# A change to a kernel

A Trainium2 kernel in Tile for eight cores. Each change is traced through the code before it is run; then its result is given, and at the end why.

## The inputs

From the reference program:

~~~python
kernel_name = 'mk_seq_preln_d1_jaxref_r8_ea5418'
~~~

The reference program's inputs, by name, type and shape, before any split over the cores:

~~~text
L0_attn_x: bfloat16 [2, 1024, 256]
L0_attn_W_K: bfloat16 [16, 128, 256]
L0_attn_W_Q: bfloat16 [16, 128, 256]
L0_attn_W_V: bfloat16 [16, 128, 256]
L0_attn_W_O: bfloat16 [256, 2048]
L0_ffn_router_weight: bfloat16 [32, 256]
L0_ffn_e_score_correction_bias: bfloat16 [32]
L0_ffn_gate_proj: bfloat16 [32, 128, 256]
L0_ffn_up_proj: bfloat16 [32, 128, 256]
L0_ffn_down_proj: bfloat16 [32, 256, 128]
L0_ffn_shared_gate: bfloat16 [256, 256]
L0_ffn_shared_up: bfloat16 [256, 256]
L0_ffn_shared_down: bfloat16 [256, 256]
~~~

## The kernel

This version passes the check below.

~~~python
import concourse.bass as bass
from concourse import mybir
from concourse.masks import make_identity
from contextlib import ExitStack
BF = mybir.dt.bfloat16
F32 = mybir.dt.float32
FH = mybir.dt.float16
ALU = mybir.AluOpType
ACTF = mybir.ActivationFunctionType
AX = mybir.AxisListType
ENG = mybir.EngineType
RG = [list(range(8))]
SCALE = 128 ** -0.5
SHIFT = -3.0
def input_shard_spec():
    return {}
def kernel(tc, ins, outs):
    nc = tc.nc
    x = ins["L0_attn_x"].rearrange("b t d -> (b t) d")
    out = outs[0].rearrange("b t d -> (b t) d")
    wq = ins["L0_attn_W_Q"].rearrange("h i d -> (h i) d")
    wk = ins["L0_attn_W_K"].rearrange("h i d -> (h i) d")
    wv = ins["L0_attn_W_V"].rearrange("h i d -> (h i) d")
    wo = ins["L0_attn_W_O"]
    rw = ins["L0_ffn_router_weight"]
    rb = ins["L0_ffn_e_score_correction_bias"]
    wg = ins["L0_ffn_gate_proj"].rearrange("e i d -> (e i) d")
    wu = ins["L0_ffn_up_proj"].rearrange("e i d -> (e i) d")
    wd = ins["L0_ffn_down_proj"].rearrange("e h i -> (e h) i")
    sg, su, sd = ins["L0_ffn_shared_gate"], ins["L0_ffn_shared_up"], ins["L0_ffn_shared_down"]
    V, A, G, PE = nc.vector, nc.scalar, nc.gpsimd, nc.tensor
    pid = nc.sync.partition_id()
    with ExitStack() as ctx:
        cp = ctx.enter_context(tc.sbuf_pool(name="cp", bufs=1))
        w2 = ctx.enter_context(tc.sbuf_pool(name="w2", bufs=2))
        hp = ctx.enter_context(tc.sbuf_pool(name="hp", bufs=4))
        dr = ctx.enter_context(tc.tile_pool(name="dr", bufs=1, space=bass.MemoryType.DRAM))
        pS = ctx.enter_context(tc.psum_pool(name="pS", bufs=3))
        pZ = ctx.enter_context(tc.psum_pool(name="pZ", bufs=3))
        pM = ctx.enter_context(tc.psum_pool(name="pM", bufs=2))
        ctx.enter_context(tc.manual_schedule(engines={ENG.PE, ENG.Activation, ENG.DVE, ENG.Pool, ENG.SP}))
        xs = []
        for c in range(4):
            t = cp.tile([128, 4, 256], BF, name=f"x{c}")
            A.dma_start(out=t[:], in_=x[c * 512:(c + 1) * 512, :].rearrange("(j p) d -> p j d", p=128))
            xs.append(t)
        def loadT(name, src, rows, cols):
            t = cp.tile([128, cols // 128, rows], BF, name=name)
            nc.sync.dma_start_transpose(out=t[:], in_=src)
            return t
        wqT = loadT("wqT", wq[bass.ds(pid * 256, 256), :], 256, 256)
        wkT = loadT("wkT", wk[bass.ds(pid * 256, 256), :], 256, 256)
        wvT = loadT("wvT", wv[bass.ds(pid * 256, 256), :], 256, 256)
        woT = loadT("woT", wo[:, bass.ds(pid * 256, 256)], 256, 256)
        mine = cp.tile([128, 3072], BF, name="mine")
        nc.sync.dma_start_transpose(out=mine[:, 0:1024].rearrange("p (a r) -> p a r", a=2), in_=wg[bass.ds(pid * 512, 512), :])
        nc.sync.dma_start_transpose(out=mine[:, 1024:2048].rearrange("p (a r) -> p a r", a=2), in_=wu[bass.ds(pid * 512, 512), :])
        nc.sync.dma_start_transpose(out=mine[:, 2048:3072].rearrange("p (a r) -> p a r", a=1), in_=wd[bass.ds(pid * 1024, 1024), :])
        xo = cp.tile([128, 2, 256], BF, name="xo")
        xv = x.rearrange("(T cc rp) d -> cc rp T d", T=2, cc=2)
        for cc in range(2):
            nc.sync.dma_start(out=xo[cc * 64:(cc + 1) * 64, :, :], in_=xv[cc][bass.ds(pid * 64, 64), :, :])
        bias = cp.tile([128, 32], BF, name="bias")
        nc.sync.dma_start(out=bias[:], in_=rb.rearrange("(o e) -> o e", o=1).broadcast_to([128, 32]))
        shn = []
        for nm, src in (("sgn", sg), ("sun", su), ("sdn", sd)):
            t = cp.tile([128, 2, 256], BF, name=nm)
            A.dma_start(out=t[:], in_=src.rearrange("(a p) d -> p a d", p=128))
            shn.append(t)
        rwn = cp.tile([32, 256], BF, name="rwn")
        A.dma_start(out=rwn[:], in_=rw[:, :])
        identh = cp.tile([128, 128], FH, name="identh")
        make_identity(nc, identh[:])
        mhalf = cp.tile([128, 4], F32, name="mhalf")
        G.memset(mhalf[:], -0.5)
        shift = cp.tile([128, 1], F32, name="shift")
        G.memset(shift[:], SHIFT)
        ident = cp.tile([128, 128], BF, name="ident")
        make_identity(nc, ident[:])
        vx = []
        for c in range(4):
            t = cp.tile([128, 4, 2, 129], FH, name=f"vx{c}")
            G.memset(t[:, :, :, 128:129], 1.0)
            vx.append(t)
        identf = cp.tile([128, 128], F32, name="identf")
        tri = cp.tile([128, 8, 8], F32, name="tri")
        rwf = cp.tile([128, 2, 32], F32, name="rwf")
        biasf = cp.tile([128, 32], F32, name="biasf")
        rall = cp.tile([128, 32], F32, name="rall")
        def late_consts():
            make_identity(nc, identf[:])
            G.memset(tri[:], 1.0)
            G.affine_select(out=tri[:], in_=tri[:], compare_op=ALU.is_gt, fill=0.0, base=0,
                            pattern=[[1, 8], [-1, 8]], channel_multiplier=0)
            G.tensor_copy(biasf[:], bias[:])
        xT = [cp.tile([128, 2, 512], FH, name=f"xT{c}") for c in range(4)]
        qT = [cp.tile([128, 2, 512], FH, name=f"qT{c}") for c in range(4)]
        kT = [cp.tile([128, 2, 512], FH, name=f"kT{c}") for c in range(4)]
        lnst = {}
        def ln_stats(c):
            st = w2.tile([128, 4, 6], F32, name="st")
            mv = w2.tile([128, 4, 2], F32, name="mv")
            ve = w2.tile([128, 4], F32, name="ve")
            rs = w2.tile([128, 4], F32, name="rs")
            for j in range(4):
                V.bn_stats(out=st[:, j, :], in_=xs[c][:, j, :])
            for j in range(4):
                V.bn_aggr(out=mv[:, j, :], in_=st[:, j, :])
            V.tensor_scalar_add(ve[:], mv[:, :, 1], 1e-5)
            G.tensor_tensor(out=rs[:], in0=ve[:], in1=mhalf[:], op=ALU.pow)
            lnst[c] = (mv, rs)
        def ln_apply(c):
            mv, rs = lnst[c]
            xn = w2.tile([128, 4, 256], FH, name="xn")
            for j in range(4):
                V.tensor_scalar(out=xn[:, j, :], in0=xs[c][:, j, :], scalar1=mv[:, j, 0:1], scalar2=rs[:, j:j + 1],
                                op0=ALU.subtract, op1=ALU.mult)
            p = pM.tile([128, 2, 512], FH, name="m")
            for j in range(4):
                for kb in range(2):
                    PE.transpose(p[:, kb, j * 128:(j + 1) * 128], xn[:, j, kb * 128:(kb + 1) * 128], identh[:])
            V.tensor_copy(xT[c][:], p[:])
        def qkv_unit(c, u):
            p = pS.tile([128, 512], F32, name="S")
            if u < 4:
                w, dst = ((wqT, qT), (wkT, kT))[u // 2]
                h = u % 2
                for kb in range(2):
                    PE.matmul(p[:], lhsT=w[:, kb, h * 128:(h + 1) * 128], rhs=xT[c][:, kb, :], start=kb == 0, stop=kb == 1)
                A.copy(dst[c][:, h, :], p[:])
            else:
                for jj in range(2):
                    j = (u - 4) * 2 + jj
                    for kb in range(2):
                        PE.matmul(p[:, jj * 256:(jj + 1) * 256], lhsT=xT[c][:, kb, j * 128:(j + 1) * 128], rhs=wvT[:, kb, :],
                                  start=kb == 0, stop=kb == 1)
                V.tensor_copy(vx[c][:, (u - 4) * 2:(u - 3) * 2, :, 0:128], p[:].rearrange("p (j h e) -> p j h e", j=2, h=2))
        shT = []
        def shared_T(i):
            p = pM.tile([128, 2, 256], BF, name="m")
            for a in range(2):
                for kb in range(2):
                    PE.transpose(p[:, kb, a * 128:(a + 1) * 128], shn[i][:, a, kb * 128:(kb + 1) * 128], ident[:])
            t = cp.tile([128, 2, 256], BF, name=f"shT{i}")
            A.copy(t[:], p[:])
            shT.append(t)
        def router_T():
            p = pM.tile([128, 2, 32], BF, name="m")
            for kb in range(2):
                PE.transpose(p[:, kb, :], rwn[:, kb * 128:(kb + 1) * 128], ident[0:32, 0:32])
            A.copy(rwf[:], p[:])
        def s_step(c, h, u):
            s = pS.tile([128, 512], F32, name="S")
            e = hp.tile([128, 512], FH, name="P")
            P = []
            off = 0
            if u < 0:
                kbs = [(c - 1, u + 4)]
            else:
                kbs = [(c, 0)] if u == 0 else [(c, 1)] if u == 1 else [(c, 2), (c, 3)]
            for kc, kb in kbs:
                q0 = kb if kc == c else 0
                n = 512 - q0 * 128
                PE.matmul(s[:, off:off + n], lhsT=kT[kc][:, h, kb * 128:(kb + 1) * 128], rhs=qT[c][:, h, q0 * 128:],
                          start=True, stop=True)
                P.append((e, off, kc, kb, q0))
                off += n
            A.activation(out=e[:, 0:off], in_=s[:, 0:off], func=ACTF.Exp, scale=SCALE, bias=shift[:])
            if u == 2:
                dv = e[:, 0:512].rearrange("p (a b) -> p a b", a=2)[:, :, 0:128]
                G.affine_select(out=dv, in_=dv, compare_op=ALU.is_ge, fill=0.0, base=0,
                                pattern=[[0, 2], [1, 128]], channel_multiplier=-1)
            elif u >= 0:
                dv = e[:, 0:128]
                G.affine_select(out=dv, in_=dv, compare_op=ALU.is_ge, fill=0.0, base=0,
                                pattern=[[1, 128]], channel_multiplier=-1)
            return P
        zst = {}
        def av_step(c, h, P):
            for e, off, kc, kb, q0 in P:
                for qt in range(q0, 4):
                    b = qt // 2
                    first = (c, h, b) not in zst
                    if first:
                        zst[(c, h, b)] = pZ.tile([128, 2, 129], F32, name="z")
                    z = zst[(c, h, b)]
                    PE.matmul(z[:, qt % 2, :], lhsT=e[:, off + (qt - q0) * 128:off + (qt - q0 + 1) * 128],
                              rhs=vx[kc][:, kb, h, :], start=first, stop=(kc == c and kb == qt), skip_group_check=True)
        zsb = {}
        def z_evac(c, h, b):
            z = zst.pop((c, h, b))
            i = (c * 2 + h) * 4 + b * 2
            r = rall[:, i:i + 2].unsqueeze(2)
            V.reciprocal(r, z[:, :, 128:129])
            zs = w2.tile([128, 2, 128], FH, name=f"zs{b}")
            V.tensor_tensor(out=zs[:], in0=z[:, :, 0:128], in1=r.to_broadcast([128, 2, 128]), op=ALU.mult)
            zsb[(c, h, b)] = zs
        zTs = {}
        def z_tr(c, h):
            p = pM.tile([128, 512], FH, name="m")
            for qt in range(4):
                PE.transpose(p[:, qt * 128:(qt + 1) * 128], zsb[(c, h, qt // 2)][:, qt % 2, :], identh[:])
            zT = w2.tile([128, 512], FH, name=f"zT{h}")
            V.tensor_copy(zT[:], p[:])
            zTs[(c, h)] = zT
        parts = [cp.tile([128, 4, 256], FH, name=f"part{c}") for c in range(4)]
        def oproj(c, hf):
            p = pS.tile([128, 512], F32, name="S")
            for q in range(2):
                qt = hf * 2 + q
                for h in range(2):
                    PE.matmul(p[:, q * 256:(q + 1) * 256], lhsT=zTs[(c, h)][:].rearrange("p (a f) -> p f a", f=4)[:, qt, :],
                              rhs=woT[:, h, :], start=h == 0, stop=h == 1)
            V.tensor_copy(parts[c][:, hf * 2:hf * 2 + 2, :].rearrange("p a b -> p (a b)"), p[:])
        res = [cp.tile([128, 256], FH, name=f"res{T}") for T in range(2)]
        def reduce_chunk(c):
            part = parts[c]
            dst = res[c // 2][(c % 2) * 64:(c % 2) * 64 + 64, :]
            with tc.collective(replica_groups=RG, shared_outs=[dst], shared_ins=[part[:]], sems=1, stream=f"r{c}") as cc_:
                (recv,) = cc_.sems
                inc = cc_.remote_dma_broadcast_einops(dst, part[:], remote_sem=recv, reduce="R (S t) j d -> S (t j) d",
                                                      op=ALU.add)
                cc_.wait_inc(recv, inc, acquire=[dst], acquire_for_writing=[part[:]])
        info = [{}, {}]
        def route_a(T):
            x1 = cp.tile([128, 256], F32, name=f"x1_{T}")
            V.tensor_tensor(out=x1[:], in0=res[T][:], in1=xo[:, T, :], op=ALU.add)
            st = w2.tile([128, 6], F32, name="st2")
            mv = w2.tile([128, 2], F32, name="mv2")
            ve = w2.tile([128, 1], F32, name="ve2")
            rs = w2.tile([128, 1], F32, name="rs2")
            V.bn_stats(out=st[:], in_=x1[:])
            V.bn_aggr(out=mv[:], in_=st[:])
            V.tensor_scalar_add(ve[:], mv[:, 1:2], 1e-5)
            G.tensor_tensor(out=rs[:], in0=ve[:], in1=mhalf[:, 0:1], op=ALU.pow)
            xn = w2.tile([128, 256], F32, name="xn2")
            V.tensor_scalar(out=xn[:], in0=x1[:], scalar1=mv[:, 0:1], scalar2=rs[:], op0=ALU.subtract, op1=ALU.mult)
            info[T].update(x1=x1, xn=xn)
        def route_b(T):
            xn = info[T]["xn"]
            p = pM.tile([128, 2, 128], F32, name="m")
            for kb in range(2):
                PE.transpose(p[:, kb, :], xn[:, kb * 128:(kb + 1) * 128], identf[:])
            xnf = w2.tile([128, 2, 128], F32, name="xnf")
            xnb = cp.tile([128, 2, 128], BF, name=f"xnb{T}")
            V.tensor_copy(xnf[:], p[:])
            V.tensor_copy(xnb[:], p[:])
            info[T].update(xnf=xnf, xnb=xnb)
        def route_c(T):
            xnf = info[T]["xnf"]
            lg = pM.tile([128, 32], F32, name="m")
            for kb in range(2):
                PE.matmul(lg[:], lhsT=xnf[:, kb, :], rhs=rwf[:, kb, :], start=kb == 0, stop=kb == 1)
            en = w2.tile([128, 32], F32, name="en")
            A.activation(out=en[:], in_=lg[:], func=ACTF.Exp, scale=-1.0)
            info[T].update(en=en)
        def route_d(T):
            en = info[T]["en"]
            den = w2.tile([128, 32], F32, name="den")
            V.tensor_scalar_add(den[:], en[:], 1.0)
            sc = w2.tile([128, 32], F32, name="sc")
            V.reciprocal(sc[:], den[:])
            sb = w2.tile([128, 32], F32, name="sb")
            V.tensor_tensor(out=sb[:], in0=sc[:], in1=biasf[:], op=ALU.add)
            s4 = sb[:].rearrange("p (g a b) -> p g a b", g=8, a=2)
            mx = w2.tile([128, 8, 2], F32, name="mx")
            sm = w2.tile([128, 8, 2], F32, name="sm")
            V.tensor_tensor(out=mx[:], in0=s4[:, :, :, 0], in1=s4[:, :, :, 1], op=ALU.max)
            V.tensor_tensor(out=sm[:], in0=s4[:, :, :, 0], in1=s4[:, :, :, 1], op=ALU.add)
            g1 = w2.tile([128, 8], F32, name="g1")
            g2 = w2.tile([128, 8], F32, name="g2")
            gs = w2.tile([128, 8], F32, name="gs")
            V.tensor_tensor(out=g1[:], in0=mx[:, :, 0], in1=mx[:, :, 1], op=ALU.add)
            V.tensor_tensor(out=g2[:], in0=sm[:, :, 0], in1=sm[:, :, 1], op=ALU.max)
            V.tensor_tensor(out=gs[:], in0=g1[:], in1=g2[:], op=ALU.max)
            ga = w2.tile([128, 8, 8], F32, name="ga")
            gb = w2.tile([128, 8, 8], F32, name="gb")
            gi = gs[:].unsqueeze(2).to_broadcast([128, 8, 8])
            gj = gs[:].unsqueeze(1).to_broadcast([128, 8, 8])
            V.tensor_tensor(out=ga[:], in0=gj, in1=gi, op=ALU.is_gt)
            V.tensor_tensor(out=gb[:], in0=gj, in1=gi, op=ALU.is_equal)
            V.tensor_tensor(out=gb[:], in0=gb[:], in1=tri[:], op=ALU.mult)
            V.tensor_tensor(out=ga[:], in0=ga[:], in1=gb[:], op=ALU.add)
            rk = w2.tile([128, 8], F32, name="rk")
            V.tensor_reduce(out=rk[:], in_=ga[:], axis=AX.X, op=ALU.add)
            gm = w2.tile([128, 8], F32, name="gm")
            V.tensor_scalar(out=gm[:], in0=rk[:], scalar1=3.5, scalar2=None, op0=ALU.is_lt)
            ms = w2.tile([128, 8, 4], F32, name="ms")
            V.tensor_tensor(out=ms[:], in0=sb[:].rearrange("p (g e) -> p g e", g=8),
                            in1=gm[:].unsqueeze(2).to_broadcast([128, 8, 4]), op=ALU.mult)
            msf = ms[:].rearrange("p g e -> p (g e)")
            V.tensor_scalar_add(msf, msf, 0.0)
            m8 = w2.tile([128, 8], F32, name="m8")
            V.max(out=m8[:], in_=msf)
            mr = w2.tile([128, 32], F32, name="mr")
            V.match_replace(out=mr[:], in_to_replace=m8[:], in_values=msf, imm_value=-3e38)
            w = w2.tile([128, 32], F32, name="w")
            V.tensor_scalar(out=w[:], in0=mr[:], scalar1=-2e38, scalar2=None, op0=ALU.is_lt)
            V.tensor_tensor(out=w[:], in0=w[:], in1=sc[:], op=ALU.mult)
            ws = w2.tile([128, 1], F32, name="ws")
            V.tensor_reduce(out=ws[:], in_=w[:], axis=AX.X, op=ALU.add)
            V.tensor_scalar_add(ws[:], ws[:], 1e-20)
            V.reciprocal(ws[:], ws[:])
            cb = w2.tile([128, 32], BF, name="cb")
            V.tensor_scalar(out=cb[:], in0=w[:], scalar1=ws[:], scalar2=2.5, op0=ALU.mult, op1=ALU.mult)
            info[T].update(cb=cb)
        def route_e(T):
            pt = pM.tile([32, 128], BF, name="m")
            PE.transpose(pt[:], info[T]["cb"][:], ident[:])
            ct = w2.tile([32, 128], BF, name="ct")
            V.tensor_copy(ct[:], pt[:])
            cd = dr.tile([1, 4096], BF, name=f"cd{T}")
            nc.sync.dma_start(out=cd[:].rearrange("o (e t) -> (o e) t", e=32), in_=ct[:])
            cB = cp.tile([128, 32, 128], BF, name=f"cB{T}")
            nc.sync.dma_start(out=cB[:].rearrange("p e t -> p (e t)"), in_=cd[:].broadcast_to([128, 4096]))
            info[T].update(cB=cB)
        ylive = {}
        def gu_step(T, R):
            ne = 2 if R is None else 4
            n = ne * 128
            xnb = info[T]["xnb"]
            g = pS.tile([128, 512], F32, name="S")
            u = pZ.tile([128, 512], F32, name="z")
            for dst, si, base in ((g, 0, 0), (u, 1, 1024)):
                for e in range(ne):
                    for kb in range(2):
                        lw = shT[si][:, kb, e * 128:(e + 1) * 128] if R is None else \
                            gall[:, R, base + kb * 512 + e * 128:base + kb * 512 + (e + 1) * 128]
                        PE.matmul(dst[:, e * 128:(e + 1) * 128], lhsT=lw, rhs=xnb[:, kb, :], start=kb == 0, stop=kb == 1)
            s = hp.tile([128, 512], BF, name="s")
            A.activation(out=s[:, 0:n], in_=g[:, 0:n], func=ACTF.Silu)
            hh = hp.tile([128, 512], BF, name="hh")
            V.tensor_tensor(out=hh[:, 0:n], in0=s[:, 0:n], in1=u[:, 0:n], op=ALU.mult)
            if R is not None:
                hc = hp.tile([128, 512], BF, name="hc")
                V.tensor_tensor(out=hc[:], in0=hh[:], in1=info[T]["cB"][:, R * 4:(R + 1) * 4, :].rearrange("p e t -> p (e t)"), op=ALU.mult)
                hh = hc
            return hh
        def down_step(T, R, hh, first, last):
            ne = 2 if R is None else 4
            if first:
                ylive[T] = pZ.tile([128, 256], F32, name="z")
            y = ylive[T]
            for e in range(ne):
                rhs = shT[2][:, e, :] if R is None else gall[:, R, 2048 + e * 256:2048 + (e + 1) * 256]
                PE.matmul(y[:], lhsT=hh[:, e * 128:(e + 1) * 128], rhs=rhs, start=first and e == 0, stop=last and e == ne - 1)
        def finish(T):
            o = w2.tile([128, 256], BF, name="o")
            V.tensor_tensor(out=o[:], in0=ylive[T][:], in1=info[T]["x1"][:], op=ALU.add)
            oall = cp.tile([128, 8, 256], BF, name=f"oall{T}")
            with tc.collective(replica_groups=RG, shared_outs=[oall[:]], sems=1, stream=f"o{T}") as cc_:
                (recv,) = cc_.sems
                inc = cc_.remote_dma_broadcast_einops(oall[:], o[:], remote_sem=recv, repeat="R p f -> S p R f")
                cc_.wait_inc(recv, inc, acquire=[oall[:]])
            ov = out.rearrange("(T cc R p) d -> T cc p R d", T=2, cc=2, R=8)
            for cc in range(2):
                eng = nc.sync if cc == 0 else A
                eng.dma_start(out=ov[T, cc], in_=oall[cc * 64:(cc + 1) * 64, :, :])
        ln_stats(0)
        ln_apply(0)
        ln_stats(1)
        ln_apply(1)
        for u in (0, 2, 1, 3, 4, 5):
            qkv_unit(0, u)
        for i in range(3):
            shared_T(i)
        router_T()
        gall = cp.tile([128, 8, 3072], BF, name="gall")
        with tc.collective(replica_groups=RG, shared_outs=[gall[:]], sems=1, stream="w") as cc_:
            (recv,) = cc_.sems
            inc = cc_.remote_dma_broadcast_einops(gall[:], mine[:], remote_sem=recv, repeat="R p f -> S p R f")
            cc_.wait_inc(recv, inc, acquire=[gall[:]])
        late_consts()
        steps = []
        for c in range(4):
            for h in range(2):
                for u in ([-4, -3, -2, -1] if c % 2 else []) + [0, 1, 2]:
                    steps.append((c, h, u))
        first_of = {c: min(i for i, s in enumerate(steps) if s[0] == c) for c in range(4)}
        due = {}
        def at(i, fn):
            due.setdefault(i, []).append(fn)
        order = (0, 2, 1, 3, 4, 5)
        for n, u in enumerate(order):
            at(n, lambda u=u: qkv_unit(1, u))
        at(first_of[1] + 0, lambda: ln_stats(2))
        at(first_of[1] + 2, lambda: ln_apply(2))
        for n, u in enumerate(order):
            at(first_of[1] + 4 + n, lambda u=u: qkv_unit(2, u))
        at(first_of[1] + 8, lambda: ln_stats(3))
        at(first_of[1] + 11, lambda: ln_apply(3))
        for n, u in enumerate(order):
            at(first_of[2] + n, lambda u=u: qkv_unit(3, u))
        f3 = first_of[3]
        at(f3 + 2, lambda: route_a(0))
        at(f3 + 4, lambda: route_b(0))
        at(f3 + 5, lambda: route_c(0))
        at(f3 + 6, lambda: route_d(0))
        at(f3 + 8, lambda: route_e(0))
        for c in range(4):
            for h in range(2):
                last = max(i for i, s in enumerate(steps) if s[:2] == (c, h))
                at(last + 1, lambda c=c, h=h: z_evac(c, h, 0))
                at(last + 2, lambda c=c, h=h: z_evac(c, h, 1))
                fin = c == 3 and h == 1
                at(last + (3 if fin else 4), lambda c=c, h=h: z_tr(c, h))
                if h == 1:
                    at(last + (4 if fin else 5), lambda c=c: oproj(c, 0))
                    at(last + (4 if fin else 6), lambda c=c: oproj(c, 1))
                    at(last + (5 if fin else 8), lambda c=c: reduce_chunk(c))
        n = len(steps)
        ffn = []
        for T in range(2):
            for R in [None] + list(range(8)):
                ffn.append((T, R))
        LOOK = 2
        Ps, hhs = {}, {}
        total = n + 2
        i = 0
        nf = len(ffn)
        f0 = n - 0
        at(f0 + 6, lambda: route_a(1))
        at(f0 + 7, lambda: route_b(1))
        at(f0 + 7, lambda: route_c(1))
        at(f0 + 8, lambda: route_d(1))
        at(f0 + 8, lambda: route_e(1))
        for i in range(max(n + 2, f0 + nf + LOOK)):
            if i < n:
                Ps[i] = s_step(*steps[i])
            j = i - f0
            if 0 <= j < nf:
                hhs[j] = gu_step(*ffn[j])
            if 0 <= i - 2 < n:
                c, h, u = steps[i - 2]
                av_step(c, h, Ps.pop(i - 2))
            if 0 <= j - LOOK < nf:
                T, R = ffn[j - LOOK]
                down_step(T, R, hhs.pop(j - LOOK), R is None, R == 7)
                if R == 7:
                    finish(T)
            for fn in due.pop(i, []):
                fn()
        assert not due, due
~~~

## The check

Each version is built for the chip and then run in the instruction-level simulator with its race detector on. The run must end, and the outputs must be finite and agree with the reference within bounds. A version can fail by a data race, a semaphore race, a deadlock, NaN or inf, wrong values, a read of memory that it has not written, or a refusal by the build. The simulator fills memory that was never written with NaN and refuses most reads of bytes that still belong to an earlier tile. Tile gives a tile its slot at its first write; tiles of one tag take their slots in the order in which the code first writes them, while other ready work may be reordered; a deadlock over slots is found when the kernel is built. The race detector takes semaphore waits and drains, with what follows from them, as order. Queue order serves between TensorE's matmuls and transposes, except in the row-tile case below; on another engine it does not order a compute instruction's write after an earlier compute instruction's read, whatever the distance. It also counts as data races, when nothing orders them, two engines on one PSUM bank and 32-partition quadrant, reads included; two matmuls from different row tiles of one tiling mode into one bank and quadrant; and two Pool instructions in which different Q7 cores both read or both write the same 16 partitions, the cores being counted from each operand's start partition. A wait on an engine's compute instruction covers its earlier compute instructions. Most reads of SBUF or PSUM bytes last written under another tensor's name are refused, padding included.

## Change 1, to the kernel above

~~~diff
--- before.py
+++ after.py
@@ -34,24 +34,27 @@
         cp = ctx.enter_context(tc.sbuf_pool(name="cp", bufs=1))
         w2 = ctx.enter_context(tc.sbuf_pool(name="w2", bufs=2))
         hp = ctx.enter_context(tc.sbuf_pool(name="hp", bufs=4))
+        hq = ctx.enter_context(tc.sbuf_pool(name="hq", bufs=8))
         dr = ctx.enter_context(tc.tile_pool(name="dr", bufs=1, space=bass.MemoryType.DRAM))
         pS = ctx.enter_context(tc.psum_pool(name="pS", bufs=3))
         pZ = ctx.enter_context(tc.psum_pool(name="pZ", bufs=3))
         pM = ctx.enter_context(tc.psum_pool(name="pM", bufs=2))
         ctx.enter_context(tc.manual_schedule(engines={ENG.PE, ENG.Activation, ENG.DVE, ENG.Pool, ENG.SP}))
-        xs = []
-        for c in range(4):
-            t = cp.tile([128, 4, 256], BF, name=f"x{c}")
-            A.dma_start(out=t[:], in_=x[c * 512:(c + 1) * 512, :].rearrange("(j p) d -> p j d", p=128))
-            xs.append(t)
+        xs = [cp.tile([128, 4, 256], BF, name=f"x{c}") for c in range(4)]
+        def load_x(eng, c):
+            eng.dma_start(out=xs[c][:], in_=x[c * 512:(c + 1) * 512, :].rearrange("(j p) d -> p j d", p=128))
         def loadT(name, src, rows, cols):
             t = cp.tile([128, cols // 128, rows], BF, name=name)
             nc.sync.dma_start_transpose(out=t[:], in_=src)
             return t
+        load_x(A, 0)
+        load_x(A, 1)
         wqT = loadT("wqT", wq[bass.ds(pid * 256, 256), :], 256, 256)
         wkT = loadT("wkT", wk[bass.ds(pid * 256, 256), :], 256, 256)
         wvT = loadT("wvT", wv[bass.ds(pid * 256, 256), :], 256, 256)
+        load_x(nc.sync, 2)
         woT = loadT("woT", wo[:, bass.ds(pid * 256, 256)], 256, 256)
+        load_x(nc.sync, 3)
         mine = cp.tile([128, 3072], BF, name="mine")
         nc.sync.dma_start_transpose(out=mine[:, 0:1024].rearrange("p (a r) -> p a r", a=2), in_=wg[bass.ds(pid * 512, 512), :])
         nc.sync.dma_start_transpose(out=mine[:, 1024:2048].rearrange("p (a r) -> p a r", a=2), in_=wu[bass.ds(pid * 512, 512), :])
@@ -255,6 +258,9 @@
             A.activation(out=en[:], in_=lg[:], func=ACTF.Exp, scale=-1.0)
             info[T].update(en=en)
         def route_d(T):
+            for _ in route_parts(T):
+                pass
+        def route_parts(T):
             en = info[T]["en"]
             den = w2.tile([128, 32], F32, name="den")
             V.tensor_scalar_add(den[:], en[:], 1.0)
@@ -267,12 +273,14 @@
             sm = w2.tile([128, 8, 2], F32, name="sm")
             V.tensor_tensor(out=mx[:], in0=s4[:, :, :, 0], in1=s4[:, :, :, 1], op=ALU.max)
             V.tensor_tensor(out=sm[:], in0=s4[:, :, :, 0], in1=s4[:, :, :, 1], op=ALU.add)
+            yield
             g1 = w2.tile([128, 8], F32, name="g1")
             g2 = w2.tile([128, 8], F32, name="g2")
             gs = w2.tile([128, 8], F32, name="gs")
             V.tensor_tensor(out=g1[:], in0=mx[:, :, 0], in1=mx[:, :, 1], op=ALU.add)
             V.tensor_tensor(out=g2[:], in0=sm[:, :, 0], in1=sm[:, :, 1], op=ALU.max)
             V.tensor_tensor(out=gs[:], in0=g1[:], in1=g2[:], op=ALU.max)
+            yield
             ga = w2.tile([128, 8, 8], F32, name="ga")
             gb = w2.tile([128, 8, 8], F32, name="gb")
             gi = gs[:].unsqueeze(2).to_broadcast([128, 8, 8])
@@ -281,6 +289,7 @@
             V.tensor_tensor(out=gb[:], in0=gj, in1=gi, op=ALU.is_equal)
             V.tensor_tensor(out=gb[:], in0=gb[:], in1=tri[:], op=ALU.mult)
             V.tensor_tensor(out=ga[:], in0=ga[:], in1=gb[:], op=ALU.add)
+            yield
             rk = w2.tile([128, 8], F32, name="rk")
             V.tensor_reduce(out=rk[:], in_=ga[:], axis=AX.X, op=ALU.add)
             gm = w2.tile([128, 8], F32, name="gm")
@@ -290,6 +299,7 @@
                             in1=gm[:].unsqueeze(2).to_broadcast([128, 8, 4]), op=ALU.mult)
             msf = ms[:].rearrange("p g e -> p (g e)")
             V.tensor_scalar_add(msf, msf, 0.0)
+            yield
             m8 = w2.tile([128, 8], F32, name="m8")
             V.max(out=m8[:], in_=msf)
             mr = w2.tile([128, 32], F32, name="mr")
@@ -297,6 +307,7 @@
             w = w2.tile([128, 32], F32, name="w")
             V.tensor_scalar(out=w[:], in0=mr[:], scalar1=-2e38, scalar2=None, op0=ALU.is_lt)
             V.tensor_tensor(out=w[:], in0=w[:], in1=sc[:], op=ALU.mult)
+            yield
             ws = w2.tile([128, 1], F32, name="ws")
             V.tensor_reduce(out=ws[:], in_=w[:], axis=AX.X, op=ALU.add)
             V.tensor_scalar_add(ws[:], ws[:], 1e-20)
@@ -329,13 +340,15 @@
                         PE.matmul(dst[:, e * 128:(e + 1) * 128], lhsT=lw, rhs=xnb[:, kb, :], start=kb == 0, stop=kb == 1)
             s = hp.tile([128, 512], BF, name="s")
             A.activation(out=s[:, 0:n], in_=g[:, 0:n], func=ACTF.Silu)
-            hh = hp.tile([128, 512], BF, name="hh")
+            hh = hq.tile([128, 512], BF, name="hh")
             V.tensor_tensor(out=hh[:, 0:n], in0=s[:, 0:n], in1=u[:, 0:n], op=ALU.mult)
-            if R is not None:
-                hc = hp.tile([128, 512], BF, name="hc")
-                V.tensor_tensor(out=hc[:], in0=hh[:], in1=info[T]["cB"][:, R * 4:(R + 1) * 4, :].rearrange("p e t -> p (e t)"), op=ALU.mult)
-                hh = hc
             return hh
+        def c_step(T, R, hh):
+            if R is None:
+                return hh
+            hc = hp.tile([128, 512], BF, name="hc")
+            V.tensor_tensor(out=hc[:], in0=hh[:], in1=info[T]["cB"][:, R * 4:(R + 1) * 4, :].rearrange("p e t -> p (e t)"), op=ALU.mult)
+            return hc
         def down_step(T, R, hh, first, last):
             ne = 2 if R is None else 4
             if first:
@@ -357,14 +370,11 @@
                 eng = nc.sync if cc == 0 else A
                 eng.dma_start(out=ov[T, cc], in_=oall[cc * 64:(cc + 1) * 64, :, :])
         ln_stats(0)
+        ln_stats(1)
         ln_apply(0)
-        ln_stats(1)
-        ln_apply(1)
         for u in (0, 2, 1, 3, 4, 5):
             qkv_unit(0, u)
-        for i in range(3):
-            shared_T(i)
-        router_T()
+        ln_apply(1)
         gall = cp.tile([128, 8, 3072], BF, name="gall")
         with tc.collective(replica_groups=RG, shared_outs=[gall[:]], sems=1, stream="w") as cc_:
             (recv,) = cc_.sems
@@ -392,11 +402,19 @@
         for n, u in enumerate(order):
             at(first_of[2] + n, lambda u=u: qkv_unit(3, u))
         f3 = first_of[3]
-        at(f3 + 2, lambda: route_a(0))
+        for i in range(3):
+            at(first_of[1] + 1 + i, lambda i=i: shared_T(i))
+        at(first_of[1] + 5, router_T)
+        at(f3 + 1, lambda: route_a(0))
         at(f3 + 4, lambda: route_b(0))
-        at(f3 + 5, lambda: route_c(0))
-        at(f3 + 6, lambda: route_d(0))
-        at(f3 + 8, lambda: route_e(0))
+        at(f3 + 6, lambda: route_c(0))
+        def part(T):
+            if "gen" not in info[T]:
+                info[T]["gen"] = route_parts(T)
+            next(info[T]["gen"], None)
+        for k in range(6):
+            at(f3 + 7 + k, lambda: part(0))
+        at(f3 + 14, lambda: route_e(0))
         for c in range(4):
             for h in range(2):
                 last = max(i for i, s in enumerate(steps) if s[:2] == (c, h))
@@ -413,18 +431,17 @@
         for T in range(2):
             for R in [None] + list(range(8)):
                 ffn.append((T, R))
-        LOOK = 2
         Ps, hhs = {}, {}
-        total = n + 2
-        i = 0
         nf = len(ffn)
-        f0 = n - 0
+        f0 = n
         at(f0 + 6, lambda: route_a(1))
         at(f0 + 7, lambda: route_b(1))
         at(f0 + 7, lambda: route_c(1))
-        at(f0 + 8, lambda: route_d(1))
-        at(f0 + 8, lambda: route_e(1))
-        for i in range(max(n + 2, f0 + nf + LOOK)):
+        for k in range(6):
+            at(f0 + 8 + k // 3, lambda: part(1))
+        at(f0 + 9, lambda: route_e(1))
+        LOOK = [2, 6]
+        for i in range(f0 + nf + LOOK[1]):
             if i < n:
                 Ps[i] = s_step(*steps[i])
             j = i - f0
@@ -433,11 +450,13 @@
             if 0 <= i - 2 < n:
                 c, h, u = steps[i - 2]
                 av_step(c, h, Ps.pop(i - 2))
-            if 0 <= j - LOOK < nf:
-                T, R = ffn[j - LOOK]
-                down_step(T, R, hhs.pop(j - LOOK), R is None, R == 7)
-                if R == 7:
-                    finish(T)
+            for T in range(2):
+                jj = j - LOOK[T]
+                if T * 9 <= jj < T * 9 + 9:
+                    R = ffn[jj][1]
+                    down_step(T, R, c_step(T, R, hhs.pop(jj)), R is None, R == 7)
+                    if R == 7:
+                        finish(T)
             for fn in due.pop(i, []):
                 fn()
         assert not due, due
~~~

### Trace

**Step 1. The hunks in order.**
- Pools: a new SBUF pool `hq`, 8 buffers, for tag `hh`.
- Loads: `xs` tiles created up front. x0 and x1 load on ACT, x2 and x3 on SP between the weight transposes.
- `route_d` becomes a wrapper over the generator `route_parts`, with five `yield`s.
- `gu_step`: `hh` moves to `hq`. The multiply by `cB` moves to `c_step`, with tag `hc` still in `hp`.
- Prologue: both `ln_stats` first, `ln_apply(1)` after `qkv_unit(0, *)`. `shared_T` and `router_T` leave the prologue.
- Schedule: `shared_T` at `first_of[1] + 1 + i`, `router_T` at `first_of[1] + 5`. `route_a(0)` moves from `f3 + 2` to `f3 + 1`, `route_c(0)` to `f3 + 6`, parts to `f3 + 7..12`, `route_e(0)` to `f3 + 14`.
- FFN tail: `LOOK = [2, 6]`. The parts of T=1 go at `f0 + 8` and `f0 + 9`, `route_e(1)` at `f0 + 9`.

**Step 2. Numbers for the schedule.** Even c has 2×3 = 6 steps, odd c has 2×7 = 14. So c=0 is 0..5, c=1 is 6..19, c=2 is 20..25, c=3 is 26..39. `first_of` = 0, 6, 20, 26. n = 40, f3 = 26, f0 = 40, nf = 18. The name `n` is reused by the `enumerate` loops, but `n = len(steps)` runs after them and before `f0 = n`.

**Step 3. SBUF space.** `hh` grows from 4×1024 to 8×1024 bytes per partition, so growth is 4 KiB. The visible tiles sum to about 184 KiB (gall 48, cB 16, xT/qT/kT 24, the others smaller), against about 208 KiB usable. Scratch inside the collective cannot be seen; the growth is small.

**Step 4. Loads on SP.** Do plain loads between transposes need a wait? The Trainium skill's DMA page says that a transpose next to ordinary DMAs needs nothing, and all transposes stay on SP. Readers of `xs[2]` and `xs[3]` are the `bn_stats` and `tensor_scalar` of `ln_stats` and `ln_apply`, ordered through tile dependencies. This one closes.

**Step 5. Prologue order.** `mv` and `rs` in `w2` have two slots: c=0 and c=1 fill them. c=2 first writes at i = 6, after `ln_apply(0)` and `ln_apply(1)`. `xT[1]` is first read by `qkv_unit(1, 0)` at i = 0, after `ln_apply(1)` in the prologue.

**Step 6. `shT` and `rwf`.** Are they written before their reads? `shared_T(i)` runs at 7, 8, 9 with `i=i` bound, appending in order. The first read is `gu_step(0, None)` at i = 40. `router_T` writes `rwf` at 11; `route_c(0)` reads it at 32. Their `pM` tiles are each emptied by a copy in the same call, so the two slots of `m` cycle.

**Step 7. The generator.** The five `yield`s follow `sm`, `gs`, `ga`, `msf` and `w`, giving six segments. T=0: `next` at 33..38; the sixth call sets `cb`, and `route_e(0)` reads it at 40. T=1: `k // 3` gives three calls at 48 and three at 49. `route_e(1)` at 49 is appended after that loop, so it comes after the sixth. `next(..., None)` absorbs the stop.

**Step 8. FFN slots.**
- T=0: jj = j − 2 runs 0..8 at j = 2..10. T=1: jj = j − 6 runs 9..17 at j = 15..23, and the loop ends at j = 23.
- At j = 15, `hhs` holds 9..15, seven tiles of eight. j = 17 takes the slot of tile 9, consumed at j = 15.
- `ylive[0]` ends at j = 10 and `ylive[1]` starts at j = 15, so one accumulator at a time holds a `z` slot.
- `cB` of T=0 is set at i = 40 and first used at j = 3. `cB` of T=1 is set at i = 49 and first used at j = 16. `xnb` of T=1 comes at i = 47, before gu j = 9.

All of this closes on the counts.

**Step 9. `route_a(0)` moved one step earlier.** It reads `in0=res[T][:]`, all 128 partitions of `res[0]`. Who writes them? `reduce_chunk(c)` writes `dst = res[c // 2][(c % 2) * 64:(c % 2) * 64 + 64, :]`: chunk 0 fills partitions 0–63, chunk 1 fills 64–127. Each is placed by `at(last + (5 if fin else 8), ...)` under `if h == 1`.
- c=0: last = 5, so chunk 0 runs at i = 13.
- c=1: last = 19, so chunk 1 runs at i = 27.
- `route_a(0)` now runs at f3 + 1 = 27, the same index. It was 28 before, which put it after chunk 1.

**Step 10. Order inside index 27.** `due.setdefault(i, []).append(fn)` keeps insertion order, and the main loop runs `for fn in due.pop(i, [])` in that order. `at(f3 + 1, lambda: route_a(0))` is executed before the `for c in range(4): for h in range(2):` loop that registers the `reduce_chunk` calls. So at i = 27 `route_a(0)` is traced first and `reduce_chunk(1)` second.

**Step 11. What the machine does then.** Could tile dependencies rescue the order? They follow the traced program: the read comes before the write, so the only edge to chunk 1 makes its write wait for the read. Nothing asks the DVE add to wait for data not yet traced. No other line writes `res[0]`; it is a `cp` tile with its own bytes. Partitions 64–127 are therefore unwritten when `V.tensor_tensor(out=x1[:], in0=res[T][:], ...)` reads them. This happens on every core and every schedule.

**Step 12. Consequence downstream.** The bytes hold the simulator's NaN fill. If the read itself were let through, `x1`, `xn`, the logits and the output rows of the second half of T=0 would be NaN. The T=1 path is clear: `reduce_chunk(2)` runs at 25 + 8 = 33 and `reduce_chunk(3)` at 39 + 5 = 44, both before `route_a(1)` at 46.

**Step 13. Weighing.** Pool slots, banks, loads, generator segments and look-ahead all close on their counts. The one fault is certain: `route_a(0)` at index 27 reads half of `res[0]` before `reduce_chunk(1)`, at the same index but later in the list, writes it. The forecast is a read of never-written memory; its appearance as NaN on the way is the nearest other label.

Verdict before the run: it reads memory that it has not written, or goes out of bounds (chance of passing: 3 in 100).

### Result

The version read memory that it had not written, or went out of bounds.

~~~text
concourse.bass_interp.WorkerFailure: Worker process crashed during simulation: 1 (exit code 1), 6 (exit code 1)
Worker 1 raised RuntimeError: Attempt to read data for sbuf tensor res0_197 (id: 50) accessed memory that's partially uninitialized
(The other workers' errors are in this exception's `raised`, and on stderr.)
~~~

## Trying a fix

Step 10 found it: at index 27 `route_a(0)` is traced before `reduce_chunk(1)`. The message's partially uninitialized `res0_197` is `res[0]`, whose partitions 64–127 are still unwritten. The read must be traced after both chunks; index 28 supplies that regardless of registration order.

~~~diff
--- before.py
+++ after.py
@@ -406,5 +406,5 @@
             at(first_of[1] + 1 + i, lambda i=i: shared_T(i))
         at(first_of[1] + 5, router_T)
-        at(f3 + 1, lambda: route_a(0))
+        at(f3 + 2, lambda: route_a(0))
         at(f3 + 4, lambda: route_b(0))
         at(f3 + 6, lambda: route_c(0))
~~~

Chunk 0 is traced at 13 and chunk 1 at 27, so the add at 28 waits for both receipts. `route_b(0)` at 30 still follows it, and the T=1 pair was already in order. No tile, slot or byte is added. What remains is a second fault the early stop hid, in the look-ahead of six or the split routing; recounted, `hh` peaks at seven of eight tiles and `z` keeps two slots free beside the accumulator, so that weighs little. Chance of passing: 93 in 100.

The patched version passed the check.

The pass confirms that the add at index 28 reads a fully written `res[0]`, and that the rest of the change holds in the simulator; the patched version was not run on a chip. The patch cures the fault and gives up only the one-index advance of `route_a(0)`. Registering that line at `f3 + 1` after the loop over chunks would also order it; that was not tried.

## Why change 1 failed

The deciding rule is a settled fact of the tools: `wait_inc` by default executes nothing, and this core's later reads and writes of the buffers in `acquire=` wait for the count. A read traced earlier gets no wait. Before the change `f3 + 2` put the add one index behind the second chunk.

A chip would be harmed: by the code nothing holds the VectorE add for chunk 1, so rows 64–127 of `x1` would come from leftover SBUF bytes. Not run on a chip.

The trace in hindsight. Steps 9 to 11 decided it, and they hold: 26 + 1 = 27 and 19 + 8 = 27, list order, then no edge that makes the add wait. Recounted: chunks at 13, 27, 33 and 44, `route_a(1)` at 46, parts at 33 to 38 and 48 to 49, down steps at j = 2..10 and 15..23. Step 3 rests on an unseen collective scratch, as it says. The patched version passed with the look-ahead, generator, pool and load changes all kept, so the doubts of steps 3, 4 and 6 to 8 are settled for the simulator. The NaN of step 12 was not seen, because the read was refused first.

To carry over. When a consumer is moved in an index-keyed schedule, compute the index of every producer of its whole operand, and where they tie, read which was registered first. A `wait_inc` traced after the read does not hold that read.
